# Batched LoRA-adapted gating followed by four normalised linear stages, residual output

A Trainium2 kernel in raw Bass, and a series of changes to it. Each change is traced through the code, then its result is given.

Each engine runs its own program inside one block, and counting semaphores are all that orders them. Matrix operands are split into a float32r high part, copied by the Scalar engine, and a low remainder, subtracted by the Vector engine, and `split_product` multiplies the pairs in three passes. A set-up phase streams weights through a ring of `RING` raw slots, builds the stage matrices with `ent_step` and the path tiles, and prepares batch 0: its adapter rows are selected by matmul, eight LoRA tiles are added to `fold` and split into `mb_h` and `mb_l`, and the gates are computed. The batch loop then runs four stages of four token tiles with a row scale and transposes between them, while the same positions prepare batch b + 1. PSUM banks, `lsum` slots and work tiles are reused, and a wait on a reader's count guards each reuse.

## The inputs

The reference program's inputs, by name, type and shape:

~~~text
x: float32 [4, 512, 512]
itok_B_0_6: int32 [4]
L0_cond_W: float32 [512, 512]
L0_cond_A: float32 [8, 16, 512]
L0_cond_Bm: float32 [8, 512, 16]
L0_cond_scalings: float32 [8]
L0_ffn_amp_w: float32 [512, 512]
L0_ffn_amp_b: float32 [512]
L0_ffn_ph_w: float32 [512, 512]
L0_ffn_ph_b: float32 [512]
L0_ffn_ent_w: float32 [2, 512, 2048]
L0_ffn_ent_b: float32 [2, 2048]
L0_ffn_ent_pw: float32 [2, 2048, 512]
L0_ffn_ent_pb: float32 [2, 512]
L0_ffn_path_w: float32 [2, 2, 512, 512]
L0_ffn_path_b: float32 [2, 2, 512]
L0_ffn_phase: float32 [2, 2, 512]
L0_ffn_ln3_g: float32 [2, 512]
L0_ffn_ln3_b: float32 [2, 512]
L0_ffn_ln4_g: float32 [2, 512]
L0_ffn_ln4_b: float32 [2, 512]
~~~

## The kernel

This version passes the check below. Parts that the changes do not touch are left out, as marked.

~~~python
import concourse.bass as bass
from concourse import mybir
from contextlib import ExitStack
import math
F32 = mybir.dt.float32
F32R = mybir.dt.float32r
I32 = mybir.dt.int32
ACT = mybir.ActivationFunctionType
ALU = mybir.AluOpType
P = 128
D = 512
B = 4
T = 512
KT = D // P
NT = T // P
L = 2
F = 2048
FT = F // P
NADAPT, RANK = 8, 16
EPS = 1e-5
STAGES = 2 * L
RING = 4
PATH_LOAD = ((7, 9, 11, 13), (2, 5, 8, 11))
PATH_TILE = ((8, 11, 13, 15), (3, 6, 9, 12))
NSLICE = 8
AMP_B, PH_B = 0, KT
ENT_B = 2 * KT
# ... lines 28 to 31 left out
SCALE = LN4_B + L * KT
NCOLS = SCALE + 1
ROUND = 1.5 * 2 ** 23
TWO_PI = [6.28125, round((2 * math.pi - 6.28125) * 2 ** 20) / 2 ** 20]
TWO_PI.append(2 * math.pi - sum(TWO_PI))
PI_BELOW = 3.1415925
class Tally:
    def __init__(self, sem):
        self.sem, self.count, self.loop = sem, 0, 0
    def enter(self, loop):
        self.loop, self.start = loop, self.count
    def leave(self, iterations):
        self.loop, self.count = 0, self.start + iterations * (self.count - self.start)
    def inc(self, instruction, engine=None):
        self.count += 1
        instruction.then_inc(self.sem, 1)
        if engine is not None:
            engine.wait_ge(self.sem, self.loop + self.count)
def build(nc, xt, xr, wc, ap, bt, aa, idx, cols, phase, pathb, entpb, gb_rows, ent, path, out):
    ctx = ExitStack()
    with ctx:
        def sb(name, shape, dt=F32):
            return ctx.enter_context(nc.sbuf_tensor(name, shape, dt))
        def sem(name):
            return ctx.enter_context(nc.semaphore(name))
# ... lines 57 to 101 left out
        bank = [ctx.enter_context(nc.psum_tensor(f"bank{i}", [P, 512], F32)) for i in range(8)]
# ... lines 103 to 118 left out
        STACK = [slice(0, 3 * RANK), slice(64, 64 + 3 * RANK)]
# ... lines 120 to 193 left out
        STEPS = []
# ... lines 195 to 199 left out
        at = {step: g for g, step in enumerate(STEPS)}
        def raw_value(g):
            return 16 * (g // RING + 1)
        def slice_columns(s):
            h, m = divmod(s, KT)
            return slice((1 - h) * D + m * P, (1 - h) * D + (m + 1) * P)
        def lora_tile(c):
            h, k = divmod(c - 1, KT)
            return k, slice((1 - h) * D, (2 - h) * D)
        def stack_rows(c):
            return STACK[(c - 1) // KT]
        def gain_col(st, k):
            if st == 0:
                return None
            base = LN3_G + (st // 2) * KT if st % 2 else LN4_G
            return col[:, base + k:base + k + 1]
        def shift_col(st, k):
            if st == 0:
                return None
            base = LN3_B + (st // 2) * KT if st % 2 else LN4_B
            return col[:, base + k:base + k + 1]
        PATH_U = [2 * l * KT for l in range(L)]
        ENT_U = [(2 * l + 1) * KT for l in range(L)]
        LO_FOLD = 3 * KT
        LORA_GROUPS = ((), (1, 2, 3), (4, 5, 6), (7, 8))
        BIAS_ORDER = (0, 1, 3, 2)
        WARM = 11
        ITEMS = NSLICE
        def order(with_next):
            y = [("Y", st, i) for st in range(STAGES) for i in range(NT)]
            s = [("S", s, 0) for s in range(NSLICE)] if with_next else []
            return y[:12] + s + y[12:]
        LAG = 2
        SELECT_AT = 1
        LORA_AT = 4
        X_AT = (7, 8)
        def transposed(item):
            return item[0] == "Y" and item[1] < STAGES - 1
        block = ctx.enter_context(nc.Block())
        @block.sync
        def _(sp):
            for k in range(KT):
                sp.dma_start(amp[:, k, :], wc[k]).then_inc(w_in[k], 16)
                sp.dma_start(fold[:, k, 0:D], ap[k, :, 0:D]).then_inc(amp_in[k], 16)
                sp.dma_start(fold[:, k, D:2 * D], ap[k, :, D:2 * D]).then_inc(ph_in[k], 16)
# ... lines 245 to 250 left out
            for g, (kind, l, k) in enumerate(STEPS):
                if g == RING - 1:
                    sp.wait_ge(rows_done, L + 1)
                if g >= RING:
                    was, wl, wk = STEPS[g - RING]
                    if was == "E":
                        sp.wait_ge(acc_done, wl * FT + wk + 1)
                    else:
                        sp.wait_ge(scaled, wl * KT + wk + 1)
                sp.dma_start(raw_slot[g % RING], (ent if kind == "E" else path)[l, k]).then_inc(
                    raw_in[g % RING], 16)
                if g == 1:
# ... lines 263 to 265 left out
                if g == RING:
                    sp.wait_ge(lo_done, LO_FOLD)
                    sp.dma_start(amp[:, :, :], xt[0]).then_inc(x_in, 16)
            def batch(b, with_next):
                if with_next:
                    sp.wait_ge(hlo, b * KT + KT)
                    sp.dma_start(amp[:, :, :], xt[bass.ds(b + 1, 1)].rearrange(
                        "a p k t -> (a p) k t")).then_inc(x_in, 16)
                for i in range(NT):
                    sp.wait_ge(out_done, b * NT + i + 1 + NT)
                    sp.dma_start(out[bass.ds(b, 1)].rearrange("a p t d -> (a p) t d")[:, i, :],
                                 res[:, i, :]).then_inc(stored[i], 16)
                if with_next:
                    for i in range(NT):
                        sp.wait_ge(stored[i], b * 16 + 16)
                    sp.dma_start(res, xr[bass.ds(b + 1, 1)].rearrange(
                        "a p t d -> (a p) t d")).then_inc(res_in, 16)
            sp.wait_ge(mod_mm, 2)
            sp.dma_start(gb[:, :, :], gb_rows.partition_broadcast(P)).then_inc(gb_in, 16)
            sp.wait_ge(acc_done, L * FT)
            sp.dma_start(res, xr[0]).then_inc(res_in, 16)
            with sp.Fori(0, B - 1) as b:
# ... lines 288 to 292 left out
        def _(pool):
            own = Tally(pool_chain)
            own.inc(nc.gpsimd.memset(ident[:, :], 0.0), pool)
            nc.gpsimd.affine_select(out=ident[:, :], in_=ident[:, :], compare_op=ALU.not_equal, fill=1.0,
                                    base=0, pattern=[[-1, P]], channel_multiplier=1).then_inc(const_done, 1)
            nc.gpsimd.memset(bias[:, :, :], 0.0).then_inc(const_done, 1)
            nc.gpsimd.memset(half_pi[:, :], math.pi / 2).then_inc(const_done, 1)
            own.inc(nc.gpsimd.memset(minus_quarter[:, :], -0.25), pool)
            nc.gpsimd.iota(target_i[:, :], [[-1, RANK]], base=0, channel_multiplier=1).then_inc(const_done, 1)
            nc.gpsimd.memset(target[:, :], -1000.0).then_inc(const_done, 1)
            own.inc(nc.gpsimd.memset(minus_half[:, :], -0.5), pool)
            own.inc(nc.gpsimd.memset(eps_sum[:, :], D * EPS), pool)
            own.inc(nc.gpsimd.memset(newton_a[:, :], -0.5 * math.sqrt(D)), pool)
            own.inc(nc.gpsimd.memset(newton_b[:, :], 1.5 * math.sqrt(D)), pool)
            nc.gpsimd.memset(corr[:, :], 0.0).then_inc(out_done, NT)
            nc.gpsimd.memset(root[:, :], 0.0).then_inc(v_done, NT)
            for l in range(L):
                pool.wait_ge(mod_in, 2 * (l + 1))
                for k in range(KT):
                    u = PATH_U[l] + k
                    g = at["P", l, k]
                    slot = raw_slot[g % RING].rearrange("p (a b) -> p a b", a=2)
                    pool.wait_ge(raw_in[g % RING], raw_value(g))
                    own.inc(nc.gpsimd.tensor_tensor(slot, slot, mod[:, :, :], ALU.mult), pool)
                    if u >= 2:
                        pool.wait_ge(stage_done, u - 1)
                    elif u == 0:
                        pool.wait_ge(llo, ITEMS)
                    own.inc(nc.gpsimd.tensor_tensor(tile[u % 2], slot[:, 0, :], slot[:, 1, :], ALU.add), pool)
                    diagonal = tile[u % 2][:, k * P:(k + 1) * P]
                    nc.gpsimd.tensor_tensor(diagonal, diagonal, ident[:, :], ALU.add).then_inc(scaled, 1)
            pool.wait_ge(acc_done, L * FT)
            nc.gpsimd.memset(ones, 1.0).then_inc(ones_done, 1)
            def token_scale(b, st, i, tiles=2):
                n = st * NT + i
                c, one = slice(n, n + tiles), slice(0, tiles)
                pool.wait_ge(sq_done, b * 16 + n + tiles)
                own.inc(nc.gpsimd.tensor_tensor(var[:, c], sumsq[:, c], eps_sum[:, one], ALU.add), pool)
                own.inc(nc.gpsimd.tensor_tensor(root[:, c], var[:, c], minus_half[:, one], ALU.pow), pool)
                own.inc(nc.gpsimd.tensor_tensor(corr[:, c], root[:, c], root[:, c], ALU.mult), pool)
                own.inc(nc.gpsimd.tensor_tensor(corr[:, c], corr[:, c], var[:, c], ALU.mult), pool)
                own.inc(nc.gpsimd.tensor_tensor(corr[:, c], corr[:, c], newton_a[:, one], ALU.mult), pool)
                own.inc(nc.gpsimd.tensor_tensor(corr[:, c], corr[:, c], newton_b[:, one], ALU.add), pool)
                nc.gpsimd.tensor_tensor(rstd[:, c], root[:, c], corr[:, c], ALU.mult).then_inc(r_done, 1)
            pool.wait_ge(gb_in, 16)
            links = 6 * STAGES * NT // 2
            def batch(b, with_next):
                for st in range(STAGES):
                    token_scale(b, st, 0)
                    if with_next or st < STAGES - 1:
                        token_scale(b, st, 2)
                    else:
                        token_scale(b, st, 2, 1)
                        token_scale(b, st, 3, 1)
                    if st == 0:
                        pool.wait_ge(res_in, b * 16 + 16)
                        for i in range(NT):
                            nc.gpsimd.tensor_tensor(res[:, i, :], res[:, i, :], gb[:, 1, :],
                                                    ALU.add).then_inc(res_done, 1)
                if with_next:
                    for i in range(NT):
                        pool.wait_ge(gained, b * NT + i + 1)
                        nc.gpsimd.tensor_tensor(res[:, i, :], work[:, i, :], res[:, i, :],
                                                ALU.add).then_inc(out_done, 1)
# ... lines 357 to 362 left out
        def _(act):
# ... lines 364 to 378 left out
            def ent_high(slot, e, source, landed):
                act.wait_ge(raw_in[source], landed)
                if e >= RING:
                    act.wait_ge(step_done, e - RING + 1)
                nc.scalar.activation(ring_h[slot], raw_slot[source].rearrange("p (a b) -> p a b", a=2),
                                     ACT.Copy).then_inc(hi_done, 1)
            def ent_split(l, k):
                g = at["E", l, k]
                ent_high(k % RING, l * FT + k, g % RING, raw_value(g))
            def stage_sum(u, source):
                nc.scalar.activation(tile[u % 2], source, ACT.Copy,
                                     accum_out=rowsum[:, u:u + 1]).then_inc(summed, 1)
            def stage_high(u, st, k):
                gain, mean = gain_col(st, k), negmean[:, u:u + 1]
                act.wait_ge(summed, u + 1)
                nc.scalar.activation(mean, rowsum[:, u:u + 1], ACT.Copy, scale=-1.0 / D).then_inc(mean_done, 1)
                act.wait_ge(mean_done, u + 1)
                nc.scalar.activation(tile[u % 2], tile[u % 2], ACT.Identity, bias=mean).then_inc(centred, 1)
                act.wait_ge(centred, u + 1)
                nc.scalar.activation(stage_h[:, st, k, :], tile[u % 2], ACT.Copy,
                                     scale=1.0 if gain is None else gain).then_inc(stage_hi, 1)
            def path_tile(l, k):
                act.wait_ge(scaled, l * KT + k + 1)
                stage_sum(PATH_U[l] + k, tile[k % 2])
                stage_high(PATH_U[l] + k, 2 * l + 1, k)
            def ent_sum(l, k):
                if k == 0:
                    act.wait_ge(step_done, (l + 1) * FT)
                act.wait_ge(stage_done, ENT_U[l] + k - 1)
                stage_sum(ENT_U[l] + k, bank[KT + k][:, :])
            def ent_tile_high(l, k):
                stage_high(ENT_U[l] + k, 2 * l, k)
            def stack_a(bb, source):
                act.wait_ge(a_mm, bb + 1)
                for rows in STACK:
                    nc.scalar.activation(a_stack[rows, :], source[STACK[0], :], ACT.Copy).then_inc(a_stacked, 1)
            def lora_high(bb, c, place):
                act.wait_ge(lsum_done, bb * ITEMS + c)
                k, q = lora_tile(c)
                nc.scalar.activation(mb_h[:, k, q], place[c % 2], ACT.Copy).then_inc(lhi, 1)
            def x_high(bb, half):
                act.wait_ge(x_in, bb * 16 + 16)
                nc.scalar.activation(x_h[:, 2 * half:2 * half + 2, :], amp[:, 2 * half:2 * half + 2, :],
                                     ACT.Copy).then_inc(xhi, 1)
            def gate(bb, s, place):
                m = s % KT
                act.wait_ge(s_mm, bb * NSLICE + s + 1)
                if s < KT:
                    nc.scalar.activation(place[m], bank[m][:, :], ACT.Tanh,
                                         bias=col[:, PH_B + m:PH_B + m + 1]).then_inc(s_act, 1)
                else:
                    nc.scalar.activation(place[m], bank[m][:, :], ACT.Sigmoid,
                                         bias=col[:, AMP_B + m:AMP_B + m + 1]).then_inc(s_act, 1)
            def turn_abs(bb, m, place):
                act.wait_ge(s_act, bb * NSLICE + m + 1)
                nc.scalar.activation(place[m], place[m], ACT.Abs,
                                     bias=minus_quarter[:, :]).then_inc(abs_done, 1)
            def turn_sin(bb, m, place):
                act.wait_ge(abs_done, bb * KT + m + 1)
                nc.scalar.activation(place[m], place[m], ACT.Sin, scale=-math.pi,
                                     bias=half_pi[:, :]).then_inc(sin_done, 1)
            def h_high(bb, m, place):
                act.wait_ge(h_done, bb * KT + m + 1)
                nc.scalar.activation(h_h[:, m, :], place[m], ACT.Copy).then_inc(hhi, 1)
            for k in range(RING):
                ent_split(0, k)
            for m in range(KT):
                act.wait_ge(m_mm, m + 1)
                nc.scalar.activation(fold[:, m, 0:D], bank[m][:, :], ACT.Copy).then_inc(m_act, 1)
            for h in range(2):
                act.wait_ge(q_mm, h + 1)
                nc.scalar.activation(q_h[:, h * D:(h + 1) * D], bank[h][:, :], ACT.Copy).then_inc(q_hi, 1)
            act.wait_ge(scaled_a, 1)
            nc.scalar.activation(am_h[:, :], a_raw, ACT.Copy).then_inc(a_split, 1)
            act.wait_ge(mod_mm, 1)
            for p in range(2):
                nc.scalar.activation(mod[:, p, :], bank[2 + p][:, :], ACT.Copy).then_inc(mod_in, 1)
            stack_a(0, bank[0])
            def ent_and_path(l, k):
                ent_split(l, k)
                if k in PATH_TILE[l]:
                    path_tile(l, PATH_TILE[l].index(k))
            for j in range(RING):
                for c in LORA_GROUPS[j]:
                    lora_high(0, c, lsum_first)
                ent_and_path(0, RING + j)
            x_high(0, 0)
            x_high(0, 1)
            for k in range(2 * RING, FT):
                ent_and_path(0, k)
            act.wait_ge(mod_mm, 2)
            for p in range(2):
                nc.scalar.activation(mod[:, p, :], bank[2 + p][:, :], ACT.Copy).then_inc(mod_in, 1)
            ent_split(1, 0)
            ent_sum(0, 0)
            ent_sum(0, 1)
            ent_tile_high(0, 0)
            gate(0, 0, gates)
            ent_tile_high(0, 1)
            ent_sum(0, 2)
            ent_split(1, 1)
            ent_tile_high(0, 2)
            gate(0, 1, gates)
            ent_sum(0, 3)
            ent_tile_high(0, 3)
            gate(0, 2, gates)
            ent_split(1, 2)
            gate(0, 3, gates)
            ent_and_path(1, 3)
            for k in range(RING, FT):
                ent_and_path(1, k)
                if k < 2 * RING:
                    turn_abs(0, k - RING, gates)
                elif k < 3 * RING:
                    turn_sin(0, k - 2 * RING, gates)
                elif k == 3 * RING:
                    nc.scalar.activation(unread[:, :], half_pi[:, :], ACT.Sigmoid)
            def bias_row_sum(n):
                st = BIAS_ORDER[n]
                act.wait_ge(bias_mm, n + 1)
                nc.scalar.activation(bias[:, st, :], bank[KT + st][:, :], ACT.Copy,
                                     accum_out=rowsum[:, 16 + st:17 + st]).then_inc(bias_sum, 1)
# ... lines 501 to 511 left out
            h_high(0, 1, gates)
            act.wait_ge(acc_done, L * FT)
            gate(0, KT + 2, turn)
            gate(0, KT + 3, turn)
# ... lines 516 to 519 left out
            def z_high(b, st, i):
                t = st * NT + i
                act.wait_ge(t_mm, b * 12 + t + 1)
                nc.scalar.activation(z_h[:, :, i * P:(i + 1) * P],
                                     bank[4 + t % 2][:, :].rearrange("p (k t) -> p k t", k=KT),
                                     ACT.Copy).then_inc(zhi, 1)
            def square(b, st, i):
                n = st * NT + i
                if n:
                    act.wait_ge(sq_done, b * 16 + n)
                act.wait_ge(v_done, b * 16 + n + 1 + NT)
                nc.scalar.activation(bank[7][:, :], work[:, i, :], ACT.Square,
                                     accum_out=sumsq[:, n:n + 1]).then_inc(sq_done, 1)
            def batch(b, with_next):
                seq = order(with_next)
                for pos, (kind, one, two) in enumerate(seq):
                    if pos >= LAG and transposed(seq[pos - LAG]):
                        z_high(b, *seq[pos - LAG][1:])
                    if kind == "Y":
                        square(b, one, two)
                    else:
                        if one == 2:
                            act.wait_ge(llo, (b + 1) * ITEMS + ITEMS)
                        gate(b + 1, one, turn if one < KT else gates)
                        if 0 < one < KT:
                            turn_abs(b + 1, one - 1, turn)
                        if one > KT:
                            h_high(b + 1, one - KT - 1, turn)
                        if one == KT - 1:
                            turn_abs(b + 1, KT - 1, turn)
                            for m in range(KT):
                                turn_sin(b + 1, m, turn)
                        if one == NSLICE - 1:
                            h_high(b + 1, KT - 1, turn)
                    if with_next:
                        if pos == SELECT_AT:
                            stack_a(b + 1, bank[6])
                        if LORA_AT <= pos < LORA_AT + NSLICE:
                            lora_high(b + 1, pos - LORA_AT + 1, lsum)
                        if pos in X_AT:
                            x_high(b + 1, pos - X_AT[0])
# ... lines 561 to 564 left out
        def _(dve):
            own = Tally(dve_chain)
            ph, kk = gb[0:4, 0, :], work[0:4, 0, :]
            def fold_low(k):
                dve.wait_ge(hi_done, 3 * k + 1)
                nc.vector.tensor_tensor(x_l[:, k, :], amp[:, k, :], x_h[:, k, :].bitcast(F32),
                                        ALU.subtract).then_inc(lo_done, 1)
                for n, c in enumerate((slice(0, D), slice(D, 2 * D))):
                    dve.wait_ge(hi_done, 3 * k + n + 2)
                    nc.vector.tensor_tensor(mb_l[:, k, c], fold[:, k, c], mb_h[:, k, c].bitcast(F32),
                                            ALU.subtract).then_inc(lo_done, 1)
            for k in range(KT):
                fold_low(k)
# ... lines 578 to 601 left out
            dve.wait_ge(a_in, 16)
            nc.vector.tensor_scalar(a_raw, a_raw, col[:, SCALE:SCALE + 1], None, ALU.mult).then_inc(scaled_a, 1)
            def select_rows(bb):
                nc.vector.tensor_scalar(select[:, :], target[:, :], idx_f[:, bass.ds(bb, 1)], None,
                                        ALU.is_equal).then_inc(select_done, 1)
            def stack_q(bb, half, source):
                dve.wait_ge(q_sel_mm, 2 * bb + half + 1)
                nc.vector.tensor_copy(q_stack[STACK[half], :], source[STACK[0], :]).then_inc(q_stacked, 1)
            def ent_low(l, k):
                raw2 = raw_slot[at["E", l, k] % RING].rearrange("p (a b) -> p a b", a=2)
                slot, e = k % RING, l * FT + k
                dve.wait_ge(hi_done, LO_FOLD + e + 1)
                nc.vector.tensor_tensor(ring_l[slot], raw2, ring_h[slot].bitcast(F32),
                                        ALU.subtract).then_inc(lo_done, 1)
                if e == 0:
                    dve.wait_ge(entpb_in, 32)
                else:
                    dve.wait_ge(acc_done, e)
                nc.vector.scalar_tensor_tensor(bias[:, 2 * l, :], raw2[:, 1, :], col[:, ENT_B + e:ENT_B + e + 1],
                                               bias[:, 2 * l, :], ALU.mult, ALU.add).then_inc(acc_done, 1)
            def stage_tile(u, st, k):
                t = tile[u % 2]
                gain, shift = gain_col(st, k), shift_col(st, k)
                if shift is not None:
                    dve.wait_ge(centred, u + 1)
                    if st % 2 == 0:
                        dve.wait_ge(acc_done, (st // 2 + 1) * FT)
                    own.inc(nc.vector.scalar_tensor_tensor(bias[:, st, :], t, shift, bias[:, st, :],
                                                           ALU.mult, ALU.add), dve)
                dve.wait_ge(stage_hi, u + 1)
                high = stage_h[:, st, k, :].bitcast(F32)
                if gain is None:
                    low = nc.vector.tensor_tensor(stage_l[:, st, k, :], t, high, ALU.subtract)
                else:
                    low = nc.vector.scalar_tensor_tensor(stage_l[:, st, k, :], t, gain, high,
                                                         ALU.mult, ALU.subtract)
                low.then_inc(stage_done, 1)
            def ent_and_path(l, k):
                ent_low(l, k)
                if k in PATH_TILE[l]:
                    path = PATH_TILE[l].index(k)
                    stage_tile(PATH_U[l] + path, 2 * l + 1, path)
            def lora_sum(bb, c, place, source):
                k, q = lora_tile(c)
                if c > 2:
                    dve.wait_ge(llo, bb * ITEMS + c - 2)
                dve.wait_ge(l_mm, bb * NSLICE + c)
                nc.vector.tensor_tensor(place[c % 2], source, fold[:, k, q], ALU.add).then_inc(lsum_done, 1)
            def lora_low(bb, c, place):
                k, q = lora_tile(c)
                dve.wait_ge(lhi, bb * ITEMS + c)
                nc.vector.tensor_tensor(mb_l[:, k, q], place[c % 2], mb_h[:, k, q].bitcast(F32),
                                        ALU.subtract).then_inc(llo, 1)
            def x_low(bb, half):
                s = slice(2 * half, 2 * half + 2)
                dve.wait_ge(xhi, bb * 2 + half + 1)
                nc.vector.tensor_tensor(x_l[:, s, :], amp[:, s, :], x_h[:, s, :].bitcast(F32),
                                        ALU.subtract).then_inc(xlo, 1)
            for k in range(RING):
                ent_low(0, k)
            for m in range(KT):
                dve.wait_ge(m_mm, KT + m + 1)
                nc.vector.tensor_copy(fold[:, m, D:2 * D], bank[KT + m][:, :]).then_inc(m_dve, 1)
            select_rows(0)
            for h in range(2):
                dve.wait_ge(q_hi, h + 1)
                nc.vector.tensor_tensor(q_l[:, h * D:(h + 1) * D], bank[h][:, :],
                                        q_h[:, h * D:(h + 1) * D].bitcast(F32), ALU.subtract).then_inc(q_lo, 1)
            dve.wait_ge(a_split, 1)
            nc.vector.tensor_tensor(am_l[:, :], a_raw, am_h[:, :].bitcast(F32), ALU.subtract).then_inc(a_split, 1)
            dve.wait_ge(m_act, KT)
            for j in range(RING):
                if j == 0:
                    stack_q(0, 0, bank[1])
                    stack_q(0, 1, bank[0])
                for c in LORA_GROUPS[j]:
                    lora_sum(0, c, lsum_first, bank[(c + 1) % 4][:, :])
                    if c > 1:
                        lora_low(0, c - 1, lsum_first)
                if j == RING - 1:
                    lora_low(0, ITEMS, lsum_first)
                ent_and_path(0, RING + j)
            x_low(0, 0)
            x_low(0, 1)
            def ent_tile(l, k):
                stage_tile(ENT_U[l] + k, 2 * l, k)
            def h_product(bb, m, place, gate):
                dve.wait_ge(sin_done, bb * KT + m + 1)
                dve.wait_ge(s_act, bb * NSLICE + KT + m + 1)
                nc.vector.scalar_tensor_tensor(place[m], place[m], math.sqrt(2), gate[m],
                                               ALU.mult, ALU.mult).then_inc(h_done, 1)
            def h_low(bb, m, place):
                dve.wait_ge(hhi, bb * KT + m + 1)
                nc.vector.tensor_tensor(h_l[:, m, :], place[m], h_h[:, m, :].bitcast(F32),
                                        ALU.subtract).then_inc(hlo, 1)
            for k in range(2 * RING, FT):
                ent_and_path(0, k)
            ent_low(1, 0)
            ent_tile(0, 0)
            ent_tile(0, 1)
            ent_low(1, 1)
            ent_tile(0, 2)
            ent_tile(0, 3)
            for k in range(2, FT):
                ent_and_path(1, k)
            ent_tile(1, 0)
            ent_tile(1, 1)
# ... lines 709 to 715 left out
            def bias_centre(n):
                st = BIAS_ORDER[n]
                c = slice(16 + st, 17 + st)
                dve.wait_ge(bias_sum, n + 1)
                own.inc(nc.vector.tensor_scalar(negmean[:, c], rowsum[:, c], -1.0 / D, None, ALU.mult), dve)
                nc.vector.tensor_scalar(bias[:, st, :], bias[:, st, :], negmean[:, c], None,
                                        ALU.add).then_inc(bias_done, 1)
            h_product(0, 3, gates, turn)
            h_low(0, 2, gates)
# ... lines 725 to 739 left out
            def z_low(b, st, i):
                t = st * NT + i
                dve.wait_ge(zhi, b * 12 + t + 1)
                nc.vector.tensor_tensor(z_l[:, :, i * P:(i + 1) * P],
                                        bank[4 + t % 2][:, :].rearrange("p (k t) -> p k t", k=KT),
                                        z_h[:, :, i * P:(i + 1) * P].bitcast(F32), ALU.subtract).then_inc(zlo, 1)
            def gain_out(b, i, alone=False):
                n = (STAGES - 1) * NT + i
                dve.wait_ge(r_done, b * 8 + n // 2 + 1 + (alone and i == NT - 1))
                nc.vector.scalar_tensor_tensor(work[:, i, :], work[:, i, :], rstd[:, n:n + 1], gb[:, 0, :],
                                               ALU.mult, ALU.mult).then_inc(gained, 1)
            def finish(b, i):
                dve.wait_ge(gained, b * NT + i + 1)
                dve.wait_ge(res_done, b * NT + i + 1)
                nc.vector.tensor_tensor(res[:, i, :], work[:, i, :], res[:, i, :], ALU.add).then_inc(out_done, 1)
            def batch(b, with_next):
                seq = order(with_next)
                for pos, (kind, one, two) in enumerate(seq):
                    if kind == "Y":
                        stage_out(b, one, two)
                        if not with_next and (one, two) == (STAGES - 1, 2):
                            gain_out(b, 0)
                            finish(b, 0)
                            gain_out(b, 1)
                    elif one >= KT:
                        h_product(b + 1, one - KT, turn, gates)
                        if one > KT:
                            h_low(b + 1, one - KT - 1, turn)
                        if one == NSLICE - 1:
                            h_low(b + 1, KT - 1, turn)
                    if pos >= LAG and transposed(seq[pos - LAG]):
                        z_low(b, *seq[pos - LAG][1:])
                    if with_next:
                        if pos == 0:
                            select_rows(b + 1)
                        if SELECT_AT < pos < LORA_AT:
                            stack_q(b + 1, pos - SELECT_AT - 1, bank[6])
                        if LORA_AT <= pos < LORA_AT + NSLICE:
                            c = pos - LORA_AT + 1
                            lora_sum(b + 1, c, lsum, bank[6][:, :])
                            lora_low(b + 1, c, lsum)
                        if pos in X_AT:
                            x_low(b + 1, pos - X_AT[0])
                if with_next:
                    for i in range(NT):
                        gain_out(b, i)
                else:
                    finish(b, 1)
                    for i in range(2, NT):
                        gain_out(b, i, True)
                        finish(b, i)
# ... lines 791 to 794 left out
        def _(pe):
            def split_product(dst, parts):
                passes = [(a, b) for lh, ll, rh, rl in parts for a, b in ((lh, rh), (lh, rl), (ll, rh))]
                for n, (a, b) in enumerate(passes):
                    last = nc.tensor.matmul(dst, a, b, start=n == 0, stop=n == len(passes) - 1)
                return last
            def fold_step(slot_h, slot_l, rhs_h, rhs_l, first_bank, first, final, each=None, identity=False):
                for m in range(KT):
                    s = slice(m * P, (m + 1) * P)
# ... lines 804 to 823 left out
            for h in range(2):
                pe.wait_ge(m_act, h + 1)
                c = slice(h * D, (h + 1) * D)
                split_product(bank[h][:, :], [
                    (am_h[:, k * P:(k + 1) * P], am_l[:, k * P:(k + 1) * P], mb_h[:, k, c], mb_l[:, k, c])
                    for k in range(KT)]).then_inc(q_mm, 1)
            def spread_mod(l, first_bank):
                for p in range(2):
                    row = 2 * l + p
                    last = nc.tensor.matmul(bank[first_bank + p][:, :], ident[0:4, row:row + 1].to_broadcast([4, P]),
                                            mod_rows, start=True, stop=True)
                last.then_inc(mod_mm, 1)
            def ent_step(l, j, value, first, final):
                pe.wait_ge(lo_done, LO_FOLD + value)
                fold_step(ring_h[j][:, 0, :], ring_l[j][:, 0, :], ring_h[j][:, 1, :], ring_l[j][:, 1, :],
                          KT, first, final, identity=final).then_inc(step_done, 1)
            def ent_rest(l):
                with pe.Fori(0, FT // RING - 2) as i:
                    for j in range(RING):
                        ent_step(l, j, l * FT + RING + j + 1 + i * RING, False, False)
            def ent_last(l):
                for j in range(RING):
                    ent_step(l, j, (l + 1) * FT - RING + j + 1, False, j == RING - 1)
            def select_a(bb, dst):
                pe.wait_ge(select_done, bb + 1)
                nc.tensor.matmul(dst[STACK[0], :], pick_a_high, am_h[:, :], start=True, stop=False)
                nc.tensor.matmul(dst[STACK[0], :], pick_a_low, am_l[:, :], start=False,
                                 stop=True).then_inc(a_mm, 1)
            def select_q(bb, half, dst):
                c = slice((1 - half) * D, (2 - half) * D)
                nc.tensor.matmul(dst[STACK[0], :], pick_q_high, q_h[:, c], start=True, stop=False)
                nc.tensor.matmul(dst[STACK[0], :], pick_q_low, q_l[:, c], start=False,
                                 stop=True).then_inc(q_sel_mm, 1)
            def lora_product(bb, c, dst):
                k, _ = lora_tile(c)
                rows = stack_rows(c)
                if c == 1:
                    pe.wait_ge(a_stacked, 2 * bb + 2)
                    pe.wait_ge(q_stacked, 2 * bb + 2)
                nc.tensor.matmul(dst, a_stack[rows, k * P:(k + 1) * P], q_stack[rows, :], start=True,
                                 stop=True).then_inc(l_mm, 1)
            pe.wait_ge(rows_done, 1)
            pe.wait_ge(m_act, KT)
            spread_mod(0, 2)
            pe.wait_ge(m_dve, KT)
            for j in range(RING):
                ent_step(0, j, j + 1, j == 0, False)
                if j == 0:
                    pe.wait_ge(a_split, 2)
                    pe.wait_ge(q_lo, 2)
                    select_a(0, bank[0])
                    select_q(0, 0, bank[1])
                    pe.wait_ge(a_stacked, 2)
                    select_q(0, 1, bank[0])
                for c in LORA_GROUPS[j]:
                    if c == 1:
                        pe.wait_ge(mod_in, 2)
                    if c > 4:
                        pe.wait_ge(lsum_done, c - 4)
                    lora_product(0, c, bank[(c + 1) % 4][:, :])
            ent_rest(0)
            pe.wait_ge(lsum_done, ITEMS)
            spread_mod(1, 2)
            ent_last(0)
            def slice_product(bb, s, dst):
                c = slice_columns(s)
                if s == 0:
                    pe.wait_ge(xlo, bb * 2 + 2)
                    pe.wait_ge(llo, bb * ITEMS + KT)
                if s == KT:
                    pe.wait_ge(llo, bb * ITEMS + ITEMS)
                split_product(dst, [(mb_h[:, k, c], mb_l[:, k, c], x_h[:, k, :], x_l[:, k, :])
                                    for k in range(KT)]).then_inc(s_mm, 1)
            for s in range(KT):
                if s == 2:
                    pe.wait_ge(mod_in, 4)
                slice_product(0, s, bank[s][:, :])
            pe.wait_ge(summed, ENT_U[0] + KT)
            for j in range(RING):
                ent_step(1, j, FT + j + 1, j == 0, False)
            ent_rest(1)
            ent_last(1)
            def spread_bias(n):
                st = BIAS_ORDER[n]
                pe.wait_ge(stage_done, STAGES * KT if st == 2 else ENT_U[1])
                nc.tensor.matmul(bank[KT + st][:, :], ones, bias[:, st, :], start=True,
                                 stop=True).then_inc(bias_mm, 1)
            for m in range(KT):
                pe.wait_ge(s_act, m + 1)
                slice_product(0, KT + m, bank[m][:, :])
            pe.wait_ge(summed, ENT_U[1] + KT)
            pe.wait_ge(ones_done, 1)
            for n in range(STAGES):
                spread_bias(n)
            def stage_product(b, st, i, with_next):
                n = st * NT + i
                s = slice(i * P, (i + 1) * P)
                if st == 0:
                    if i == 0:
                        pe.wait_ge(s_act, b * NSLICE + NSLICE)
                        pe.wait_ge(hlo, b * KT + KT)
                    src_h, src_l = h_h, h_l
                else:
# ... lines 927 to 929 left out
                if st == STAGES - 1 and with_next:
                    pe.wait_ge(s_act, b * NSLICE + NSLICE + KT + i + 1)
                split_product(bank[i][:, :], [(src_h[:, k, s], src_l[:, k, s], stage_h[:, st, k, :],
                                               stage_l[:, st, k, :]) for k in range(KT)]).then_inc(y_mm, 1)
            def transpose_tile(b, st, i):
                t = st * NT + i
                pe.wait_ge(v_done, b * 16 + t + 1 + NT)
                if t >= 2:
                    pe.wait_ge(zlo, b * 12 + t - 1)
                for k in range(KT):
                    last = nc.tensor.transpose(bank[4 + t % 2][:, k * P:(k + 1) * P], work[:, i, k * P:(k + 1) * P],
                                               ident[:, :])
                last.then_inc(t_mm, 1)
            def batch(b, with_next):
                seq = order(with_next)
                for pos, (kind, one, two) in enumerate(seq):
                    if kind == "Y":
                        stage_product(b, one, two, with_next)
                    else:
                        if one < KT:
                            pe.wait_ge(v_done, b * 16 + 2 * NT + one + 1 + NT)
                        else:
                            pe.wait_ge(s_act, b * NSLICE + NSLICE + one - KT + 1)
                        slice_product(b + 1, one, bank[one % KT][:, :])
                    if pos >= LAG and transposed(seq[pos - LAG]):
                        transpose_tile(b, *seq[pos - LAG][1:])
                    if with_next and pos == SELECT_AT:
                        select_a(b + 1, bank[6])
                    if with_next and SELECT_AT < pos < LORA_AT:
                        half = pos - SELECT_AT - 1
                        if half == 0:
                            pe.wait_ge(a_stacked, 2 * (b + 1) + 2)
                        else:
                            pe.wait_ge(q_stacked, 2 * (b + 1) + 1)
                        select_q(b + 1, half, bank[6])
                    if with_next and LORA_AT <= pos < LORA_AT + NSLICE:
                        c = pos - LORA_AT + 1
                        if c > 1:
                            pe.wait_ge(lsum_done, (b + 1) * ITEMS + c - 1)
                        lora_product(b + 1, c, bank[6][:, :])
# ... lines 970 to 972 left out
def kernel(**inputs):
# ... lines 974 to 976 left out
    def a(name):
        return np.asarray(inputs[name])
    def columns(v, tiles):
        return v.reshape(-1, tiles, P).transpose(2, 0, 1).reshape(P, -1)
# ... lines 981 to 1004 left out
    for name, v in arrays.items():
        v = np.ascontiguousarray(v)
        sent["in_" + name] = v
        args.append(nc.dram_tensor("in_" + name, v.shape, mybir.dt.from_np(v.dtype), kind="ExternalInput").ap())
    out = nc.dram_tensor("out_0", (B, P, NT, D), F32, kind="ExternalOutput").ap()
# ... lines 1010 to 1013 left out
~~~

## The check

Each version is built for the chip and then run in the instruction-level simulator with its race detector on. The run must end, and the outputs must be finite and agree with the reference within bounds. A version can fail by a data race (a PSUM bank conflict among them), a semaphore race, a deadlock, NaN or inf, wrong values, a read of memory that it has not written, or a refusal by the build. The simulator fills memory that was never written with NaN and refuses most reads of bytes that still belong to an earlier tile.

## Change 1, to the kernel above

~~~diff
--- before.py
+++ after.py
@@ -222,6 +222,7 @@
         ENT_U = [(2 * l + 1) * KT for l in range(L)]
         LO_FOLD = 3 * KT
         LORA_GROUPS = ((), (1, 2, 3), (4, 5, 6), (7, 8))
+        X_FIRST = (9, 12)
         BIAS_ORDER = (0, 1, 3, 2)
         WARM = 11
         ITEMS = NSLICE
@@ -230,8 +231,8 @@
             s = [("S", s, 0) for s in range(NSLICE)] if with_next else []
             return y[:12] + s + y[12:]
         LAG = 2
-        SELECT_AT = 1
-        LORA_AT = 4
+        SELECT_AT = 2
+        LORA_AT = 5
         X_AT = (7, 8)
         def transposed(item):
             return item[0] == "Y" and item[1] < STAGES - 1
@@ -306,6 +307,11 @@
             own.inc(nc.gpsimd.memset(newton_b[:, :], 1.5 * math.sqrt(D)), pool)
             nc.gpsimd.memset(corr[:, :], 0.0).then_inc(out_done, NT)
             nc.gpsimd.memset(root[:, :], 0.0).then_inc(v_done, NT)
+            for c in range(1, ITEMS + 1):
+                k, q = lora_tile(c)
+                pool.wait_ge(lhi, c)
+                nc.gpsimd.tensor_tensor(mb_l[:, k, q], lsum_first[c % 2], mb_h[:, k, q].bitcast(F32),
+                                        ALU.subtract).then_inc(llo, 1)
             for l in range(L):
                 pool.wait_ge(mod_in, 2 * (l + 1))
                 for k in range(KT):
@@ -462,10 +468,10 @@
                 for c in LORA_GROUPS[j]:
                     lora_high(0, c, lsum_first)
                 ent_and_path(0, RING + j)
-            x_high(0, 0)
-            x_high(0, 1)
             for k in range(2 * RING, FT):
                 ent_and_path(0, k)
+                if k in X_FIRST:
+                    x_high(0, X_FIRST.index(k))
             act.wait_ge(mod_mm, 2)
             for p in range(2):
                 nc.scalar.activation(mod[:, p, :], bank[2 + p][:, :], ACT.Copy).then_inc(mod_in, 1)
@@ -673,16 +679,10 @@
             for j in range(RING):
                 if j == 0:
                     stack_q(0, 0, bank[1])
-                    stack_q(0, 1, bank[0])
+                    stack_q(0, 1, bank[2])
                 for c in LORA_GROUPS[j]:
-                    lora_sum(0, c, lsum_first, bank[(c + 1) % 4][:, :])
-                    if c > 1:
-                        lora_low(0, c - 1, lsum_first)
-                if j == RING - 1:
-                    lora_low(0, ITEMS, lsum_first)
+                    lora_sum(0, c, lsum_first, bank[(c + 2) % 4][:, :])
                 ent_and_path(0, RING + j)
-            x_low(0, 0)
-            x_low(0, 1)
             def ent_tile(l, k):
                 stage_tile(ENT_U[l] + k, 2 * l, k)
             def h_product(bb, m, place, gate):
@@ -696,6 +696,8 @@
                                         ALU.subtract).then_inc(hlo, 1)
             for k in range(2 * RING, FT):
                 ent_and_path(0, k)
+                if k in X_FIRST:
+                    x_low(0, X_FIRST.index(k))
             ent_low(1, 0)
             ent_tile(0, 0)
             ent_tile(0, 1)
@@ -777,7 +779,8 @@
                         if LORA_AT <= pos < LORA_AT + NSLICE:
                             c = pos - LORA_AT + 1
                             lora_sum(b + 1, c, lsum, bank[6][:, :])
-                            lora_low(b + 1, c, lsum)
+                        if LORA_AT < pos <= LORA_AT + NSLICE:
+                            lora_low(b + 1, pos - LORA_AT, lsum)
                         if pos in X_AT:
                             x_low(b + 1, pos - X_AT[0])
                 if with_next:
~~~

The change moves the first batch's `lora_low` work to the Pool engine, spreads the first `x_high` and `x_low` over later steps, shifts `SELECT_AT` and `LORA_AT`, and renumbers the banks that `stack_q` and `lora_sum` read. Two things are to be checked: whether those banks are the ones `select_q` and `lora_product` write, and whether each `lsum_first` and `lsum` slot is rewritten only after its low part is taken.

The Vector engine now reads `stack_q(0, 1, bank[2])` and adds tile c from `bank[(c + 2) % 4]`. The Tensor engine keeps `select_q(0, 1, bank[0])` and `lora_product(0, c, bank[(c + 1) % 4][:, :])`. Product 1 lands in bank 2 and product 2 in bank 3, while `lora_sum` for c = 1 reads bank 3. Group `(1, 2, 3)` issues product 2 with no wait, since `if c > 4` guards later tiles only, and that `lora_sum` waits only for `l_mm` of 1. The write and the read of bank 3 are unordered on the same quadrants, a collision by the Trainium skill's "PSUM — Partial Sum Buffer".

The slots hold. `lora_sum` for c > 2 waits for `llo` of c - 2, which Pool raises once per tile after `lhi`; in the batch loop `lora_low` for c - 2 stands one position before `lora_sum` for c.

A second fault is `stack_q(0, 1, bank[2])`, which copies `spread_mod(0, 2)` output. That earlier read is ordered by `q_sel_mm` and `q_stacked`, so it spoils values only; bank 3 is the first unordered access.

Verdict: it fails with a data race.

Result: the version failed with a data race.

~~~text
PsumBankConflict: PSUM bank conflict (core 0): DVE READ(bank3) and the earlier PE WRITE(bank3) both use PSUM bank 3, partitions 0-31, and nothing orders them: the earlier instruction is PE instruction #165 and engine DVE is only synchronized with PE instructions through #164. Two engines may not access one 2048-byte PSUM bank within the same 32-partition quadrant at the same time, reads included and whether or not their bytes overlap (here partitions 0-127 on PE and 0-127 on DVE): the bank is one single-ported RAM per partition and the hardware does not arbitrate. On trn2 the NEFF runs to completion and NRT reports TRAINIUM_NC_ERROR_TYPE_PSUM_COLLISION (NRT_EXEC_COMPLETED_WITH_ERR, code 1004), a colliding read can return corrupted data and a colliding Activation or DVE write is mostly dropped; measured for every pairing of a PE write, an Activation read or write and a DVE read or write in one block, clean across quadrants and across banks. Order the two with a semaphore wait, or put them on different banks. (neuron-cc's scheduler fences such pairs, in a pass concourse does not run; Tile serializes the accesses to each PSUM bank.)
[cut]
~~~

## Change 2, to the kernel above

~~~diff
--- before.py
+++ after.py
@@ -222,6 +222,7 @@
         ENT_U = [(2 * l + 1) * KT for l in range(L)]
         LO_FOLD = 3 * KT
         LORA_GROUPS = ((), (1, 2, 3), (4, 5, 6), (7, 8))
+        X_FIRST = (9, 12)
         BIAS_ORDER = (0, 1, 3, 2)
         WARM = 11
         ITEMS = NSLICE
@@ -230,8 +231,8 @@
             s = [("S", s, 0) for s in range(NSLICE)] if with_next else []
             return y[:12] + s + y[12:]
         LAG = 2
-        SELECT_AT = 1
-        LORA_AT = 4
+        SELECT_AT = 2
+        LORA_AT = 5
         X_AT = (7, 8)
         def transposed(item):
             return item[0] == "Y" and item[1] < STAGES - 1
@@ -306,6 +307,11 @@
             own.inc(nc.gpsimd.memset(newton_b[:, :], 1.5 * math.sqrt(D)), pool)
             nc.gpsimd.memset(corr[:, :], 0.0).then_inc(out_done, NT)
             nc.gpsimd.memset(root[:, :], 0.0).then_inc(v_done, NT)
+            for c in range(1, ITEMS + 1):
+                k, q = lora_tile(c)
+                pool.wait_ge(lhi, c)
+                nc.gpsimd.tensor_tensor(mb_l[:, k, q], lsum_first[c % 2], mb_h[:, k, q].bitcast(F32),
+                                        ALU.subtract).then_inc(llo, 1)
             for l in range(L):
                 pool.wait_ge(mod_in, 2 * (l + 1))
                 for k in range(KT):
@@ -462,10 +468,10 @@
                 for c in LORA_GROUPS[j]:
                     lora_high(0, c, lsum_first)
                 ent_and_path(0, RING + j)
-            x_high(0, 0)
-            x_high(0, 1)
             for k in range(2 * RING, FT):
                 ent_and_path(0, k)
+                if k in X_FIRST:
+                    x_high(0, X_FIRST.index(k))
             act.wait_ge(mod_mm, 2)
             for p in range(2):
                 nc.scalar.activation(mod[:, p, :], bank[2 + p][:, :], ACT.Copy).then_inc(mod_in, 1)
@@ -673,16 +679,10 @@
             for j in range(RING):
                 if j == 0:
                     stack_q(0, 0, bank[1])
-                    stack_q(0, 1, bank[0])
+                    stack_q(0, 1, bank[2])
                 for c in LORA_GROUPS[j]:
-                    lora_sum(0, c, lsum_first, bank[(c + 1) % 4][:, :])
-                    if c > 1:
-                        lora_low(0, c - 1, lsum_first)
-                if j == RING - 1:
-                    lora_low(0, ITEMS, lsum_first)
+                    lora_sum(0, c, lsum_first, bank[(c + 2) % 4][:, :])
                 ent_and_path(0, RING + j)
-            x_low(0, 0)
-            x_low(0, 1)
             def ent_tile(l, k):
                 stage_tile(ENT_U[l] + k, 2 * l, k)
             def h_product(bb, m, place, gate):
@@ -696,6 +696,8 @@
                                         ALU.subtract).then_inc(hlo, 1)
             for k in range(2 * RING, FT):
                 ent_and_path(0, k)
+                if k in X_FIRST:
+                    x_low(0, X_FIRST.index(k))
             ent_low(1, 0)
             ent_tile(0, 0)
             ent_tile(0, 1)
@@ -873,14 +875,12 @@
                     pe.wait_ge(q_lo, 2)
                     select_a(0, bank[0])
                     select_q(0, 0, bank[1])
-                    pe.wait_ge(a_stacked, 2)
-                    select_q(0, 1, bank[0])
+                    pe.wait_ge(mod_in, 2)
+                    select_q(0, 1, bank[2])
                 for c in LORA_GROUPS[j]:
-                    if c == 1:
-                        pe.wait_ge(mod_in, 2)
                     if c > 4:
                         pe.wait_ge(lsum_done, c - 4)
-                    lora_product(0, c, bank[(c + 1) % 4][:, :])
+                    lora_product(0, c, bank[(c + 2) % 4][:, :])
             ent_rest(0)
             pe.wait_ge(lsum_done, ITEMS)
             spread_mod(1, 2)
~~~

The change gives the first batch's low parts to the Pool engine, moves the first `x_high` and `x_low` later, shifts `SELECT_AT` and `LORA_AT`, and renumbers the first LoRA banks. Two things are to be checked: whether every bank `select_q` and `lora_product` overwrite has been read by then, and whether `llo` keeps `lora_sum` from rewriting an `lsum_first` slot that the Pool engine still needs.

Bank 0 takes `select_a` and bank 1 the first Q half after `q_lo` of 2. Bank 2 takes the second half after `mod_in` of 2, when the Scalar engine has copied banks 2 and 3. Product 1 goes to bank 3, emptied by that wait. Its waits for `a_stacked` and `q_stacked` of 2 show banks 0, 1 and 2 copied, and products 2, 3 and 4 take those. Products 5 to 8 return to banks 3, 0, 1 and 2 behind `lsum_done` of 1 to 4. The Vector engine reads these same banks after `q_sel_mm` and `l_mm`.

`lora_sum` for c reuses slot c % 2 after `llo` of c - 2. In the first batch only Pool raises `llo`, eight times in order, each after `lhi` of c, so the count covers the Scalar and the Pool reader. The chain runs forward: `lhi` of c needs `lsum_done` of c, which needs `llo` of c - 2. All eight `lora_high` calls precede `path_tile(0, 0)` at k = 8, so Pool's path loop is reached. `x_high` and `x_low` both stand at k = 9 and 12, giving the two `xlo`. In the batch loop the Scalar, Vector and Tensor programs share both moved offsets, and tile 8, now at position 12, still precedes the waits for all eight `llo` at positions 14 and 16.

Verdict: it passes the check.

Result: the version passed the check.

## Change 3, on top of change 2

~~~diff
--- before.py
+++ after.py
@@ -206,6 +206,8 @@
         def lora_tile(c):
             h, k = divmod(c - 1, KT)
             return k, slice((1 - h) * D, (2 - h) * D)
+        def first_bank(c):
+            return (c + 2) % 4 if c <= KT else (c - 1) % 2
         def stack_rows(c):
             return STACK[(c - 1) // KT]
         def gain_col(st, k):
@@ -221,8 +223,9 @@
         PATH_U = [2 * l * KT for l in range(L)]
         ENT_U = [(2 * l + 1) * KT for l in range(L)]
         LO_FOLD = 3 * KT
-        LORA_GROUPS = ((), (1, 2, 3), (4, 5, 6), (7, 8))
-        X_FIRST = (9, 12)
+        LORA_EARLY = {1: (1, 2), 2: (3, 4)}
+        LORA_LATE = {12: (5, 6), 13: (7, 8)}
+        X_FIRST = (8, 9, 10, 11)
         BIAS_ORDER = (0, 1, 3, 2)
         WARM = 11
         ITEMS = NSLICE
@@ -422,10 +425,9 @@
                 act.wait_ge(lsum_done, bb * ITEMS + c)
                 k, q = lora_tile(c)
                 nc.scalar.activation(mb_h[:, k, q], place[c % 2], ACT.Copy).then_inc(lhi, 1)
-            def x_high(bb, half):
+            def x_high(bb, k):
                 act.wait_ge(x_in, bb * 16 + 16)
-                nc.scalar.activation(x_h[:, 2 * half:2 * half + 2, :], amp[:, 2 * half:2 * half + 2, :],
-                                     ACT.Copy).then_inc(xhi, 1)
+                nc.scalar.activation(x_h[:, k, :], amp[:, k, :], ACT.Copy).then_inc(xhi, 1)
             def gate(bb, s, place):
                 m = s % KT
                 act.wait_ge(s_mm, bb * NSLICE + s + 1)
@@ -465,11 +467,13 @@
                 if k in PATH_TILE[l]:
                     path_tile(l, PATH_TILE[l].index(k))
             for j in range(RING):
-                for c in LORA_GROUPS[j]:
+                for c in LORA_EARLY.get(j, ()):
                     lora_high(0, c, lsum_first)
                 ent_and_path(0, RING + j)
             for k in range(2 * RING, FT):
                 ent_and_path(0, k)
+                for c in LORA_LATE.get(k - 2, ()):
+                    lora_high(0, c, gates)
                 if k in X_FIRST:
                     x_high(0, X_FIRST.index(k))
             act.wait_ge(mod_mm, 2)
@@ -479,6 +483,7 @@
             ent_sum(0, 0)
             ent_sum(0, 1)
             ent_tile_high(0, 0)
+            act.wait_ge(llo, ITEMS)
             gate(0, 0, gates)
             ent_tile_high(0, 1)
             ent_sum(0, 2)
@@ -658,10 +663,9 @@
                 dve.wait_ge(lhi, bb * ITEMS + c)
                 nc.vector.tensor_tensor(mb_l[:, k, q], place[c % 2], mb_h[:, k, q].bitcast(F32),
                                         ALU.subtract).then_inc(llo, 1)
-            def x_low(bb, half):
-                s = slice(2 * half, 2 * half + 2)
-                dve.wait_ge(xhi, bb * 2 + half + 1)
-                nc.vector.tensor_tensor(x_l[:, s, :], amp[:, s, :], x_h[:, s, :].bitcast(F32),
+            def x_low(bb, k):
+                dve.wait_ge(xhi, bb * KT + k + 1)
+                nc.vector.tensor_tensor(x_l[:, k, :], amp[:, k, :], x_h[:, k, :].bitcast(F32),
                                         ALU.subtract).then_inc(xlo, 1)
             for k in range(RING):
                 ent_low(0, k)
@@ -680,8 +684,11 @@
                 if j == 0:
                     stack_q(0, 0, bank[1])
                     stack_q(0, 1, bank[2])
-                for c in LORA_GROUPS[j]:
-                    lora_sum(0, c, lsum_first, bank[(c + 2) % 4][:, :])
+                early = LORA_EARLY.get(j, ())
+                for c in early:
+                    lora_sum(0, c, lsum_first, bank[first_bank(c)][:, :])
+                for c in early:
+                    lora_low(0, c, lsum_first)
                 ent_and_path(0, RING + j)
             def ent_tile(l, k):
                 stage_tile(ENT_U[l] + k, 2 * l, k)
@@ -696,6 +703,13 @@
                                         ALU.subtract).then_inc(hlo, 1)
             for k in range(2 * RING, FT):
                 ent_and_path(0, k)
+                late = LORA_LATE.get(k - 2, ())
+                if 5 in late:
+                    dve.wait_ge(xlo, KT)
+                for c in late:
+                    lora_sum(0, c, gates, bank[first_bank(c)][:, :])
+                for c in late:
+                    lora_low(0, c, gates)
                 if k in X_FIRST:
                     x_low(0, X_FIRST.index(k))
             ent_low(1, 0)
@@ -779,7 +793,8 @@
                         if LORA_AT <= pos < LORA_AT + NSLICE:
                             c = pos - LORA_AT + 1
                             lora_sum(b + 1, c, lsum, bank[6][:, :])
-                            lora_low(b + 1, c, lsum)
+                        if LORA_AT < pos <= LORA_AT + NSLICE:
+                            lora_low(b + 1, pos - LORA_AT, lsum)
                         if pos in X_AT:
                             x_low(b + 1, pos - X_AT[0])
                 if with_next:
@@ -846,6 +861,10 @@
             def ent_last(l):
                 for j in range(RING):
                     ent_step(l, j, (l + 1) * FT - RING + j + 1, False, j == RING - 1)
+                    for c in LORA_LATE.get(FT - RING + j, ()) if l == 0 else ():
+                        if c > 6:
+                            pe.wait_ge(lsum_done, c - 2)
+                        lora_product(0, c, bank[first_bank(c)][:, :])
             def select_a(bb, dst):
                 pe.wait_ge(select_done, bb + 1)
                 nc.tensor.matmul(dst[STACK[0], :], pick_a_high, am_h[:, :], start=True, stop=False)
@@ -877,24 +896,24 @@
                     select_q(0, 0, bank[1])
                     pe.wait_ge(mod_in, 2)
                     select_q(0, 1, bank[2])
-                for c in LORA_GROUPS[j]:
-                    if c > 4:
-                        pe.wait_ge(lsum_done, c - 4)
-                    lora_product(0, c, bank[(c + 2) % 4][:, :])
+                for c in LORA_EARLY.get(j, ()):
+                    lora_product(0, c, bank[first_bank(c)][:, :])
             ent_rest(0)
-            pe.wait_ge(lsum_done, ITEMS)
+            pe.wait_ge(lsum_done, KT)
             spread_mod(1, 2)
             ent_last(0)
             def slice_product(bb, s, dst):
                 c = slice_columns(s)
                 if s == 0:
-                    pe.wait_ge(xlo, bb * 2 + 2)
+                    pe.wait_ge(xlo, bb * KT + KT)
                     pe.wait_ge(llo, bb * ITEMS + KT)
                 if s == KT:
                     pe.wait_ge(llo, bb * ITEMS + ITEMS)
                 split_product(dst, [(mb_h[:, k, c], mb_l[:, k, c], x_h[:, k, :], x_l[:, k, :])
                                     for k in range(KT)]).then_inc(s_mm, 1)
             for s in range(KT):
+                if s == 0:
+                    pe.wait_ge(lsum_done, ITEMS)
                 if s == 2:
                     pe.wait_ge(mod_in, 4)
                 slice_product(0, s, bank[s][:, :])
~~~

The change splits the first LoRA tiles into early and late groups, the late ones staged in `gates`, calls `lora_low` for them on the Vector engine, and makes `x_high` and `x_low` work per `k`. Two things are to be checked: whether each first-batch `mb_l` tile is written once with one `llo` increment, and whether every batch produces the `KT` increments of `xlo` that `slice_product` awaits.

The version it starts from holds a Pool loop over c = 1 to 8 that waits for `lhi` of c, writes `mb_l[:, k, q]` and raises `llo`; the diff leaves it standing. The added `lora_low(0, c, lsum_first)` writes the same tiles on the Vector engine for c = 1 to 4, and `lora_low(0, c, gates)` for 5 to 8. At c = 1 both writers are released by `lhi` of 1. That count follows `lsum_done` of 1, so it places Pool after `lora_sum` but not after the Vector subtract. Two writes of one `mb_l` tile are unordered, and each tile has two `llo` increments.

The same loop also closes a circle: Pool parks on `lhi` of 5, which the Scalar engine raises at k = 14, while that engine parks at k = 8 on `scaled` of 1, raised by Pool after the loop.

For `xlo`, `X_FIRST` gives four, but `X_AT` is still `(7, 8)`, so batch 1 reaches 6 where `slice_product` awaits 8. Both lie behind the first tile's pair, issued at j = 1.

Verdict: it fails with a data race.

Result: the version failed with a data race.

~~~text
RaceCondition: Single-core race (core 0)
WRITE(mb_l) without proper synchronization with prior op WRITE(mb_l) which is DVE instruction #53, but this WRITE is only synchronized with DVE instructions through #51.
Prior Instruction I-1493 : DVE TensorTensor wait:S[lhi]>=1 out=[dt.float32r@mb_l_set+512:[[4096, 128], [1, 512]]] in=[dt.float32@work_set+1536:[[2048, 128], [1, 512]], dt.float32@mb_h_set+512:[[4096, 128], [1, 512]]] op=AluOpType.subtract  update:S[llo]++1
Current Instruction I-252 :  PL TensorTensor wait:S[lhi]>=1 out=[dt.float32r@mb_l_set+512:[[4096, 128], [1, 512]]] in=[dt.float32@work_set+1536:[[2048, 128], [1, 512]], dt.float32@mb_h_set+512:[[4096, 128], [1, 512]]] op=AluOpType.subtract  update:S[llo]++1
~~~

## Change 4, on top of change 2

~~~diff
--- before.py
+++ after.py
@@ -679,10 +679,16 @@
             for j in range(RING):
                 if j == 0:
                     stack_q(0, 0, bank[1])
-                    stack_q(0, 1, bank[2])
+                    stack_q(0, 1, bank[0])
                 for c in LORA_GROUPS[j]:
-                    lora_sum(0, c, lsum_first, bank[(c + 2) % 4][:, :])
+                    lora_sum(0, c, lsum_first, bank[(c + 1) % 4][:, :])
+                    if c > 1:
+                        lora_low(0, c - 1, lsum_first)
+                if j == RING - 1:
+                    lora_low(0, ITEMS, lsum_first)
                 ent_and_path(0, RING + j)
+            x_low(0, 0)
+            x_low(0, 1)
             def ent_tile(l, k):
                 stage_tile(ENT_U[l] + k, 2 * l, k)
             def h_product(bb, m, place, gate):
@@ -779,7 +785,8 @@
                         if LORA_AT <= pos < LORA_AT + NSLICE:
                             c = pos - LORA_AT + 1
                             lora_sum(b + 1, c, lsum, bank[6][:, :])
-                            lora_low(b + 1, c, lsum)
+                        if LORA_AT < pos <= LORA_AT + NSLICE:
+                            lora_low(b + 1, pos - LORA_AT, lsum)
                         if pos in X_AT:
                             x_low(b + 1, pos - X_AT[0])
                 if with_next:
~~~

The change alters the Vector engine's first-batch bank numbers, adds `lora_low` and `x_low` calls there, and runs `lora_low` one position later in the batch loop. Two things are to be checked: whether `stack_q` and `lora_sum` read the banks `select_q` and `lora_product` write, and whether the first batch's `x_low` and `lora_low` run once per piece, with waits on `xhi` and `lhi` that can be met.

In the version it starts from, the Tensor engine runs `select_a(0, bank[0])`, then `select_q(0, 1, bank[2])` behind `mod_in` of 2, with no wait on `a_stacked` between them. The Vector engine now copies `stack_q(0, 1, bank[0])` after `q_sel_mm` of 2. The Scalar engine raises `mod_in` before `stack_a(0, bank[0])`, which reads rows 0 to 47 of bank 0 twice. So `q_sel_mm` of 2 does not follow those reads, and two engines read one bank in one quadrant unordered. The Trainium skill's "PSUM — Partial Sum Buffer" counts read against read as a collision. The copied rows are also adapter rows, not Q rows.

The pieces run twice: Pool already takes every `lora_low` of the first batch, and `x_low` still stands at k = 9 and 12. The added `x_low(0, 1)` parks on `xhi` of 2; `x_high(0, 1)` stands behind `step_done` of 9 at k = 12; that step awaits `lo_done` from `ent_low(0, 8)`, queued behind the parked `x_low`. All this comes after `stack_q` at j = 0, so bank 0 is met first.

Verdict: it fails with a data race.

Result: the version failed with a data race.

~~~text
PsumBankConflict: PSUM bank conflict (core 0): DVE READ(bank0) and the earlier Activation READ(bank0) both use PSUM bank 0, partitions 0-31, and nothing orders them: the earlier instruction is Activation instruction #31 and engine DVE is only synchronized with Activation instructions through #29. Two engines may not access one 2048-byte PSUM bank within the same 32-partition quadrant at the same time, reads included and whether or not their bytes overlap (here partitions 0-47 on Activation and 0-47 on DVE): the bank is one single-ported RAM per partition and the hardware does not arbitrate. On trn2 the NEFF runs to completion and NRT reports TRAINIUM_NC_ERROR_TYPE_PSUM_COLLISION (NRT_EXEC_COMPLETED_WITH_ERR, code 1004), a colliding read can return corrupted data and a colliding Activation or DVE write is mostly dropped; measured for every pairing of a PE write, an Activation read or write and a DVE read or write in one block, clean across quadrants and across banks. Order the two with a semaphore wait, or put them on different banks. (neuron-cc's scheduler fences such pairs, in a pass concourse does not run; Tile serializes the accesses to each PSUM bank.)
[cut]
~~~
